# A change to a kernel

A Trainium2 kernel in raw Bass. Each change is traced through the code before it is run; then its result is given, and at the end why.

## The inputs

From the reference program:

~~~python
kernel_name = 'mk_adj_ffn_d1_adj_r2_bff4db'
_drawn_inputs = setup_inputs
def setup_inputs(seed: int=0):
    np.random.seed(seed)
    _w = jnp.asarray
    def _rec_inputs():
        import jax
        import jax.numpy as jnp
        _gk = jax.random.key(seed)
        x = -0.0002928 + 1 * jax.random.normal(jax.random.fold_in(_gk, 1), (64, 128, 128), jnp.float32)
        _w = (1.0 + jnp.arange(128, dtype=jnp.float32)) ** (-0.5)
        _w = _w / _w.mean()
        _pij = jnp.clip(0.03125 * _w[:, None] * _w[None, :], 0.0, 1.0)
        _a = jax.random.uniform(jax.random.fold_in(_gk, 2), (64, 128, 128)) < _pij
        adj = _a.astype(jnp.int32)
        return (x, adj)
    x, adj = _rec_inputs()
    def _L0_gnn_setup():
        import jax, jax.numpy as jnp
        import numpy as np
        ALPHA = 0.2
        NEG_BIG = -9000000000000000.0
        key = jax.random.key(seed)
        k1, k2, k3, k4 = jax.random.split(key, 4)
        B, N, Fin, Fout = (8, 1024, 128, 128)
        h = jax.random.normal(k1, (B, N, Fin), dtype=jnp.float32)
        adj = jax.random.randint(k2, (B, N, N), 0, 2, dtype=jnp.int32)
        gain = 1.414
        limW = gain * np.sqrt(6.0 / (Fin + Fout))
        W = jax.random.uniform(k3, (Fin, Fout), dtype=jnp.float32, minval=-limW, maxval=limW)
        lima = gain * np.sqrt(6.0 / (2 * Fout + 1))
        a = jax.random.uniform(k4, (2 * Fout, 1), dtype=jnp.float32, minval=-lima, maxval=lima)
        return {'h': h, 'adj': adj, 'W': W, 'a': a}
    _L0_gnn_all = _L0_gnn_setup()
    _L0_gnn_in = {k: v for k, v in _L0_gnn_all.items() if k in ('W', 'a')}
    del _L0_gnn_all
    def _L0_ffn_setup():
        import jax, jax.numpy as jnp
        import numpy as np
        D_MODEL = 128
        N_EXPERTS = 16
        HIDDEN = 256
        SCALE = 0.02
        key = jax.random.key(seed)
        ks = jax.random.split(key, 5)
        x = jax.random.normal(ks[0], (4, 4096, D_MODEL), dtype=jnp.float32)
        gate_w = jax.random.normal(ks[1], (D_MODEL, N_EXPERTS), dtype=jnp.float32) * SCALE
        gate_b = jnp.zeros((N_EXPERTS,), dtype=jnp.float32)
        w1 = jax.random.normal(ks[2], (N_EXPERTS, D_MODEL, HIDDEN), dtype=jnp.float32) * SCALE
        w2 = jax.random.normal(ks[3], (N_EXPERTS, D_MODEL, HIDDEN), dtype=jnp.float32) * SCALE
        w3 = jax.random.normal(ks[4], (N_EXPERTS, HIDDEN, D_MODEL), dtype=jnp.float32) * SCALE
        return {'x': x, 'gate_w': gate_w, 'gate_b': gate_b, 'w1': w1, 'w2': w2, 'w3': w3}
    _L0_ffn_all = _L0_ffn_setup()
    _L0_ffn_in = {k: v for k, v in _L0_ffn_all.items() if k in ('gate_w', 'gate_b', 'w1', 'w2', 'w3')}
    del _L0_ffn_all
    return {'x': x, 'adj': adj, 'L0_gnn_W': _L0_gnn_in['W'], 'L0_gnn_a': _L0_gnn_in['a'], 'L0_ffn_gate_w': _L0_ffn_in['gate_w'], 'L0_ffn_gate_b': _L0_ffn_in['gate_b'], 'L0_ffn_w1': _L0_ffn_in['w1'], 'L0_ffn_w2': _L0_ffn_in['w2'], 'L0_ffn_w3': _L0_ffn_in['w3']}
def setup_inputs(seed=0):
    import zlib
    import numpy as np
    out = dict(_drawn_inputs(seed))
    spreads = {'L0_ffn_gate_b': (0.0, 0.8)}
    factors = {'L0_ffn_gate_w': 8.0, 'L0_ffn_w1': 8.0, 'L0_ffn_w2': 8.0, 'L0_ffn_w3': 8.0}
    for name, (base, spread) in spreads.items():
        noise = np.random.default_rng([zlib.crc32(name.encode()), seed]).standard_normal(out[name].shape)
        drawn = base * np.exp(spread * noise) if base else spread * noise
        out[name] = jnp.asarray(drawn.astype(out[name].dtype))
    for name, factor in factors.items():
        out[name] = (out[name] * factor).astype(out[name].dtype)
    return out
~~~

## The kernel

This version passes the check below. Parts that the changes do not touch are left out, as marked.

~~~python
from contextlib import ExitStack
import concourse.bass as bass
from concourse import mybir
F32 = mybir.dt.float32
F32R = mybir.dt.float32r
F16 = mybir.dt.float16
BF16 = mybir.dt.bfloat16
I32 = mybir.dt.int32
U32 = mybir.dt.uint32
ALU = mybir.AluOpType
ACT = mybir.ActivationFunctionType
AX_X = mybir.AxisListType.X
P = 128
EPS = 1e-5
ALPHA = 0.2
NEG_BIG = -9000000000000000.0
def gnn_moe_kernel(nc, x, adj, gnn_w, gnn_a, gate_w, gate_b, w1, w2, w3, out):
    B, N, D = x.shape
    E, _, H = w1.shape
    assert N == P and D == P and H == 2 * P and E == 16
    Q = 4
    GROUPS = B // Q
    A = 4
    TOKENS = B * N
    K = 2
    REGION = TOKENS + P
    assert REGION % P == 0
    NOWHERE = K * TOKENS
    ROW = D + 4
    U = 16
    TILES = -(-(K * TOKENS // P + E - 1) // U) * U
    COUNT_BASE = REGION // P
    rows_dram = nc.dram_tensor("dispatched_rows", [E * REGION + P, ROW], F32).ap()
    result_dram = nc.dram_tensor("expert_results", [K * TOKENS, D], F32).ap()
    ctx = ExitStack()
    with ctx:
        def sb(name, shape, dt):
            return ctx.enter_context(nc.sbuf_tensor(name, shape, dt))
        def sem(name):
            return ctx.enter_context(nc.semaphore(name))
        bank = [ctx.enter_context(nc.psum_tensor(f"bank{i}", [P, 512], F32)) for i in range(8)]
        hT_ps, z_ps, wh_ps, pT_ps, o_ps, h2T_ps, logit_ps, rank_ps = bank
        xT_ps, mlp_ps, gT_ps, y_ps = bank[0:2], bank[2:4], bank[4:6], bank[6:8]
        x_all = sb("x_all", [P, B * D], F32)
        W = 4 * H
        w12_split = sb("w12_split", [P, E * W], F32R)
        w3s = sb("w3s", [P, E * 2 * D], F32)
        ident = sb("ident", [P, P], F32)
        ident_b = sb("ident_b", [P, P], BF16)
        before = sb("before", [P, P], F16)
        ones_h = sb("ones_h", [P, P], F16)
        ones_row = sb("ones_row", [1, P], F32)
        expert_no = sb("expert_no", [P, E], F32)
        dest_all = sb("dest_all", [P, K, B], I32)
# ... lines 55 to 74 left out
        rstd = sb("rstd", [P, 2 * Q], F32)
        shift = sb("shift", [P, 2 * Q], F32)
# ... lines 77 to 88 left out
        pre = sb("pre", [P, Q * D], F32)
        pay = sb("pay", [P, 2, K, Q, ROW], F32)
        h2T = sb("h2T", [P, Q * N], F32)
        logits = sb("logits", [P, Q, E], F32)
        top = sb("top", [P, Q, 8], F32)
        top_i = sb("top_i", [P, Q, 8], U32)
        gap = sb("gap", [P, B], F32)
        chosen = sb("chosen", [P, K, Q, E], F32)
        chosen_h = sb("chosen_h", [P, Q, E], F16)
        group_n = sb("group_n", [P, E], F32)
        count = sb("count", [P, E], F16)
        rank_of = sb("rank_of", [P, K, Q, E], F32)
        pos_f = sb("pos_f", [P, K, Q], F32)
        pos = sb("pos", [P, 2, K, Q], I32)
        gate = sb("gate", [P, K, B], F32)
        exp_gap = sb("exp_gap", [P, B], F32)
# ... lines 105 to 127 left out
        S = 4
# ... lines 129 to 131 left out
        gnn_in = sem("gnn_in")
        gate_in = sem("gate_in")
        adj_in = [sem(f"adj_in{i}") for i in range(A)]
        w12_in = sem("w12_in")
        w3_in = sem("w3_in")
        scattered = [[sem(f"scattered{i}_{k}") for k in range(K)] for i in range(2)]
        filled = sem("filled")
# ... lines 139 to 149 left out
        w12_hi_done = sem("w12_hi_done")
        w12_lo_done = sem("w12_lo_done")
# ... lines 152 to 154 left out
        h_done = sem("h_done")
        hT_done = sem("hT_done")
# ... lines 157 to 173 left out
        logit_done = sem("logit_done")
        chosen_done = sem("chosen_done")
        rank_done = sem("rank_done")
        count_done = sem("count_done")
        pos_done = sem("pos_done")
        ln_done = sem("ln_done")
        rs1_done = sem("rs1_done")
        rs2_done = sem("rs2_done")
        r_done = sem("r_done")
        rstd_done = sem("rstd_done")
        x_stats_done = sem("x_stats_done")
        x2_stats_done = sem("x2_stats_done")
        inv_done = sem("inv_done")
        pre_done = sem("pre_done")
        logit_copied = sem("logit_copied")
        top_done = sem("top_done")
        top_i_done = sem("top_i_done")
        gap_done = sem("gap_done")
        each_chosen = sem("each_chosen")
        group_n_done = sem("group_n_done")
        rank_of_done = sem("rank_of_done")
        pos_f_done = sem("pos_f_done")
        total_done = sem("total_done")
        end_done = sem("end_done")
        tab_step = sem("tab_step")
# ... lines 199 to 216 left out
        def wait(eng, s, value):
            if not isinstance(value, int) or value > 0:
                eng.wait_ge(s, value)
        def wait_apart(eng, *counts):
            if all(isinstance(n, int) for _, n in counts):
                for s, n in counts:
                    wait(eng, s, n)
                return
            counts = [(s, n if isinstance(n, int) else eng.to_reg(n)) for s, n in counts]
            eng.wait_ge(pool_const, 2)
            for s, n in counts:
                wait(eng, s, n)
        def valid(n, end):
            return not isinstance(n, int) or 0 <= n < end
        def iterations(eng, body):
            for it in range(-2, GROUPS + 3):
                body(it, it % 2)
        def tiles(eng, body):
            body(-1, U - 2)
            body(-1, U - 1)
            for j in range(U):
                body(0, j)
            with eng.Fori(1, TILES // U - 1) as trip:
                for j in range(U):
                    body(trip, j)
            for j in range(U):
                body(TILES // U - 1, j)
            for j in range(2):
                body(TILES // U, j)
        def tile_at(trip, j, ahead):
            trip, j = trip + (j + ahead) // U, (j + ahead) % U
            return trip * U + j, trip, j
        def slot_sent(g, slot):
            return 8 * Q * (g - slot)
        def cols(t, g, n=Q * D):
            return t[:, bass.ds(g * n, n)]
        def fill_up(eng, first, end):
            ends = [eng.alloc_register(f"end{e}") for e in range(first, end)]
            eng.wait_ge(end_done, 1)
            eng.reg_load(ends, end_i[0:1, first:end])
            for reg in ends:
                row = eng.snap(reg, donate=True, min_val=0, max_val=E * REGION - P)
                eng.dma_start(rows_dram[bass.ds(row, P), :], zero_rows[:, :]).then_inc(filled, 16)
        block = ctx.enter_context(nc.Block())
        @block.sync
        def _(sp):
            x_v = x.rearrange("b n f -> n b f")
            adj_v = adj.rearrange("b n m -> n b m")
            def load_x(g):
                sp.dma_start(x_all[:, g * Q * D:(g + 1) * Q * D].rearrange("p (q f) -> p q f", q=Q),
                             x_v[:, g * Q:(g + 1) * Q, :]).then_inc(x_in[g % A], 16)
            def load_adj(g):
                wait(sp, mask_done, g - A + 1)
                sp.dma_start(adj_s[:, g % A, :].rearrange("p (q m) -> p q m", q=Q),
                             adj_v[:, g * Q:(g + 1) * Q, :]).then_inc(adj_in[g % A], 16)
            def load_weights(e):
                for k, w in enumerate((w1, w2)):
                    sp.dma_start(w12_split[:, e * W + (2 + k) * H:e * W + (3 + k) * H].bitcast(F32),
                                 w[e, :, :]).then_inc(w12_in, 16)
                sp.dma_start(w3s[:, e * (2 * D):(e + 1) * (2 * D)].rearrange("p (c d) -> p c d", c=2),
                             w3[e, :, :].rearrange("(c p) d -> p c d", c=2)).then_inc(w3_in, 16)
            load_x(0)
            sp.dma_start(gw[:, :], gnn_w).then_inc(gnn_in, 16)
            sp.dma_start(a_col[:, :], gnn_a.rearrange("(k f) o -> f (k o)", k=2),
                         allow_slow_non_contiguous=True).then_inc(gnn_in, 16)
            load_adj(0)
            load_x(1)
# ... lines 284 to 302 left out
            def first_row(trip, j):
                return sp.value_load(table_r[j:j + 1, bass.ds(trip, 1)], min_val=0, max_val=E * REGION)
            def load_rows(first, trip, j):
                wait(sp, y_out[j], trip * 16)
                sp.dma_start(rows[:, j, :], rows_dram[bass.ds(first, P), :]).then_inc(rows_in[j], 16)
            AHEAD = 3
# ... lines 309 to 321 left out
            def load_res(g, s):
                wait(sp, sum_done, g - S + 1)
                for k in range(K):
                    sp.dma_start(res[:, s, k, :].rearrange("p (q d) -> p q d", q=Q),
                                 res_v[:, k, bass.ds(g * Q, Q), :]).then_inc(res_in[s][k], 16)
            for s in range(S):
                load_res(s, s)
# ... lines 329 to 333 left out
        def _(pool):
            nc.gpsimd.memset(ident[:, :], 0.0)
            nc.gpsimd.memset(ones_h[:, :], 1.0)
            nc.gpsimd.memset(before[:, :], 1.0).then_inc(pool_const, 1)
            pool.wait_ge(pool_const, 1)
            nc.gpsimd.affine_select(out=ident[:, :], in_=ident[:, :], compare_op=ALU.not_equal, fill=1.0,
                                    base=0, pattern=[[-1, P]], channel_multiplier=1)
            nc.gpsimd.affine_select(out=before[:, :], in_=before[:, :], compare_op=ALU.is_gt, fill=0.0,
                                    base=0, pattern=[[1, P]], channel_multiplier=-1)
            nc.gpsimd.iota(expert_no[:, :], [[1, E]], base=0, channel_multiplier=0,
                           allow_small_or_imprecise_dtypes=True)
            nc.gpsimd.iota(tile_no[:, :], [[1, U]], base=0, channel_multiplier=U,
                           allow_small_or_imprecise_dtypes=True)
            nc.gpsimd.iota(dest_all[:, :, :], [[TOKENS, K], [N, B]], base=0, channel_multiplier=1)
            nc.gpsimd.iota(count[:, :], [[COUNT_BASE, E]], base=0, channel_multiplier=0,
                           allow_small_or_imprecise_dtypes=True).then_inc(pool_const, 1)
            def scatter(g, slot):
                wait_apart(pool, (pos_done, g + 1),
                           (pay1_done, g + 1))
                for k in range(K):
                    for q in range(Q):
                        nc.gpsimd.indirect_dma_start(
                            out=rows_dram, out_offset=bass.IndirectOffsetOnAxis(
                                ap=pos[:, slot, k, q:q + 1].bitcast(U32), axis=0),
                            in_=pay[:, slot, k, q, :], in_offset=None,
                        ).then_inc(scattered[slot][k], 16)
            with pool.Fori(0, GROUPS // 2) as pair:
                scatter(pair * 2, 0)
                scatter(pair * 2 + 1, 1)
            def send_y(trip, j):
                wait_apart(pool, (y_copied, trip * U + (j + 1)))
                nc.gpsimd.indirect_dma_start(
                    out=result_dram, out_offset=bass.IndirectOffsetOnAxis(
                        ap=rows[:, j, D:D + 1].bitcast(U32), axis=0),
                    in_=y[:, j, :], in_offset=None, bounds_check=NOWHERE - 1, oob_is_err=False,
                ).then_inc(y_out[j], 16)
            with pool.Fori(0, TILES // U) as trip:
                for j in range(U):
                    send_y(trip, j)
            with pool.Fori(0, GROUPS // S) as trip:
                for s in range(S):
                    g = trip * S + s
                    pool.wait_ge(gated[0], g + 1)
                    nc.gpsimd.tensor_tensor(cols(x_all, g), cols(x_all, g), res[:, s, 0, :], ALU.add)\
                        .then_inc(first_added, 1)
        @block.tensor
        def _(pe):
            pe.wait_ge(pool_const, 2)
            pe.wait_ge(gnn_in, 32)
            nc.tensor.transpose(hT_ps[:, 0:P], gw[:, :], ident[:, :]).then_inc(gwT_done, 1)
            pe.wait_ge(gwT_copied, 1)
            pe.wait_ge(a_spread, 1)
            for k in range(2):
                last = nc.tensor.matmul(z_ps[:, k * P:(k + 1) * P], gwT[:, :], a_rep[:, k, :], start=True, stop=True)
            last.then_inc(wa_done, 1)
            pe.wait_ge(wa_copied, 1)
            def body(it, s):
                g = it
                if valid(g, GROUPS):
                    pe.wait_ge(h_done, g + 1)
                    wait(pe, hT_copied, g)
                    for q in range(Q):
                        last = nc.tensor.transpose(hT_ps[:, q * N:(q + 1) * N], h[:, q * D:(q + 1) * D], ident[:, :])
                    last.then_inc(hT_done, 1)
                g = it - 2
                if valid(g, GROUPS):
# ... lines 400 to 427 left out
                if valid(g, GROUPS):
# ... lines 429 to 432 left out
                    nc.tensor.matmul(z_ps[:, :], ident_b[:, :], mask[:, s, :], start=False, stop=True,
                                     skip_group_check=True).then_inc(z_done, 1)
                g = it - 3
                if valid(g, GROUPS):
                    if isinstance(g, int) and g == 0:
                        pe.wait_ge(gate_in, 16 * (1 + Q))
                    pe.wait_ge(h2T_copied, g + 1)
                    wait(pe, logit_copied, g)
                    nc.tensor.matmul(logit_ps[:, 0:Q * E], ones_row[:, :], bias_row[:, :, :], start=True, stop=False,
                                     skip_group_check=True)
                    for q in range(Q):
# ... lines 444 to 452 left out
                    last.then_inc(wh_done, 1)
                g = it - 3
                if valid(g, GROUPS):
                    pe.wait_ge(chosen_done, g + 1)
                    wait(pe, count_done, g)
                    wait(pe, rank_of_done, g)
                    nc.tensor.matmul(rank_ps[:, 0:Q * E], before[:, :], chosen_h[:, :, :], start=True, stop=False,
                                     skip_group_check=True)
                    nc.tensor.matmul(rank_ps[:, 0:Q * E], ones_h[:, :], count[:, :].unsqueeze(1).to_broadcast([P, Q, E]),
                                     start=False, stop=False, skip_group_check=True)
                    for r in range(1, Q):
                        last = nc.tensor.matmul(rank_ps[:, r * E:Q * E], ones_h[:, :], chosen_h[:, 0:Q - r, :],
                                                start=False, stop=(r == Q - 1), skip_group_check=True)
                    last.then_inc(rank_done, 1)
            iterations(pe, body)
            pe.wait_ge(count_done, GROUPS)
            pe.wait_ge(pos_done, GROUPS)
            nc.tensor.matmul(rank_ps[:, 0:E], ones_h[:, :], count[:, :], start=True, stop=True).then_inc(total_done, 1)
            pe.wait_ge(tab_done, 1)
            for k in range(2):
                last = nc.tensor.transpose(logit_ps[0:U, k * P:(k + 1) * P], tab3[:, k, :], ident[:, :])
            last.then_inc(tabT_done, 1)
            pe.wait_ge(table_done, 1)
            pe.wait_ge(w12_lo_done, E)
            pe.wait_ge(w3_in, 16 * E)
            expert_reg = [pe.alloc_register(f"expert{j}") for j in range(U)]
            expert = {}
            def load_expert(trip, j):
                pe.reg_load(expert_reg[j], table_e[j:j + 1, bass.ds(trip, 1)])
            def read_expert(j):
                expert[j] = pe.snap(expert_reg[j], min_val=0, max_val=E - 1)
            load_expert(0, 0)
            def tile(trip, j):
                n, tr, m = tile_at(trip, j, 2)
                if valid(n, TILES):
                    pe.wait_ge(rows_in[m], tr * 16 + 16)
                    nc.tensor.transpose(xT_ps[m % 2][:, 0:P], rows[:, m, 0:D], ident[:, :]).then_inc(xT_done, 1)
                n, tr, m = tile_at(trip, j, -2)
                if valid(n, TILES):
                    if j < 3:
                        read_expert(m)
                    w = w3s[:, bass.ds(expert[m] * (2 * D), 2 * D)]
                    pe.wait_ge(hidT_copied, n + 1)
                    wait(pe, y_copied, n - 1)
                    for c in range(2):
                        last = nc.tensor.matmul(y_ps[m % 2][:, 0:D], hidT[:, m % 2, c * P:(c + 1) * P],
                                                w[:, c * D:(c + 1) * D], start=(c == 0), stop=(c == 1))
                    last.then_inc(y_done, 1)
                n, tr, m = tile_at(trip, j, -1)
                if valid(n, TILES):
                    pe.wait_ge(hid_done, n + 1)
                    for c in range(2):
                        last = nc.tensor.transpose(gT_ps[m % 2][:, c * P:(c + 1) * P],
                                                   hid[:, m % 2, c * P:(c + 1) * P], ident[:, :])
                    last.then_inc(hidT_done, 1)
                n, tr, m = tile_at(trip, j, 1)
                if valid(n, TILES):
                    read_expert(m)
                    w = w12_split[:, bass.ds(expert[m] * W, W)]
                    pe.wait_ge(xT_lo_done, n + 1)
                    for k, (rows_part, w_part) in enumerate(((xT_hi, 0), (xT_lo, 0), (xT_hi, 2 * H))):
                        last = nc.tensor.matmul(mlp_ps[m % 2][:, :], rows_part[:, m % 2, :], w[:, w_part:w_part + 2 * H],
                                                start=(k == 0), stop=(k == 2))
                    last.then_inc(mlp_done, 1)
                n, tr, m = tile_at(trip, j, 2)
                if valid(n, TILES) and not (isinstance(n, int) and n == 0):
                    load_expert(tr, m)
            tiles(pe, tile)
        @block.scalar
        def _(act):
# ... lines 523 to 527 left out
            def body(it, s):
                g = it
                if valid(g, GROUPS):
                    act.wait_ge(hT_done, g + 1)
                    wait(act, wh_done, g)
                    nc.scalar.activation(hT[:, :], hT_ps[:, :], ACT.Copy).then_inc(hT_copied, 1)
                g = it - 1
                if valid(g, GROUPS):
                    act.wait_ge(e_done, g + 1)
                    wait(act, pT_done, g)
                    for q in range(Q):
                        last = nc.scalar.activation(prob[:, q * N:(q + 1) * N], neg_e[:, q * N:(q + 1) * N], ACT.Exp,
                                                    bias=neg_max[:, 1 - s, q:q + 1], scale=-1.0,
                                                    accum_out=row_sum[:, 1 - s, q:q + 1])
                    last.then_inc(prob_done, 1)
                g = it - 2
                if valid(g, GROUPS):
                    act.wait_ge(v_done, g + 1)
                    wait(act, x2_done, g)
                    nc.scalar.activation(exp_v[:, :], v1m[:, :], ACT.Exp, bias=ones_e[:, 0:1]).then_inc(exp_done, 1)
                g = it - 3
                if valid(g, GROUPS):
                    act.wait_ge(h2T_done, g + 1)
                    wait(act, logit_done, g)
                    nc.scalar.activation(h2T[:, :], h2T_ps[:, :], ACT.Copy).then_inc(h2T_copied, 1)
                g = it - 1
                if valid(g, GROUPS):
                    act.wait_ge(pT_done, g + 1)
                    wait(act, o_done, g)
                    nc.scalar.activation(probT[:, :], pT_ps[:, :], ACT.Copy).then_inc(pT_copied, 1)
                g = it
                if valid(g, GROUPS):
                    act.wait_ge(z_done, g + 1)
                    wait(act, e_done, g)
                    nc.scalar.activation(relu_z[:, :], z_ps[:, :], ACT.Relu, scale=1 / ALPHA - 1).then_inc(relu_done, 1)
                if valid(it + 2, GROUPS) or valid(it - 2, GROUPS):
                    act.wait_ge(stats_done, it + 3)
                    nc.scalar.activation(lnv[:, :], mv[:, :, 1], ACT.Ln, bias=eps_col[:, 0:1]).then_inc(ln_done, 1)
                    act.wait_ge(ln_done, it + 3)
                    nc.scalar.activation(rs0[:, :], lnv[:, :], ACT.Exp, scale=-0.5).then_inc(rs_done, 1)
                g = it
                if valid(g, GROUPS):
                    act.wait_ge(wh_done, g + 1)
                    wait(act, o_done, g - 1)
                    nc.scalar.activation(wh[:, s, :], wh_ps[:, :], ACT.Copy, bias=-1.0).then_inc(wh_copied, 1)
                g = it - 2
                if valid(g, GROUPS):
                    counts = [(rstd_done, g + 5)]
                    if not isinstance(g, int) or g >= 2:
                        counts += [(scattered[s][0], slot_sent(g, s))]
                    wait_apart(act, *counts)
                    for q in range(Q):
                        last = nc.scalar.activation(pay[:, s, 0, q, 0:D], x_all[:, bass.ds(g * (Q * D) + q * D, D)],
                                                    ACT.Identity, bias=shift[:, q:q + 1], scale=rstd[:, q:q + 1])
                    last.then_inc(pay0_done, 1)
            iterations(act, body)
            act.wait_ge(w12_in, 32 * E)
            for e in range(E):
                nc.scalar.activation(w12_split[:, e * W:e * W + 2 * H],
                                     w12_split[:, e * W + 2 * H:(e + 1) * W].bitcast(F32), ACT.Copy).then_inc(w12_hi_done, 1)
            act.wait_ge(gap_done, GROUPS)
            nc.scalar.activation(exp_gap[:, :], gap[:, :], ACT.Exp).then_inc(gap_exp, 1)
            fill_up(act, E // 2, E)
            nc.scalar.preload_act_table_set("silu_and_others")
            def tile(trip, j):
                n, tr, m = tile_at(trip, j, 0)
                if valid(n, TILES):
                    act.wait_ge(mlp_done, n + 1)
                    wait(act, hid_done, n - 1)
                    nc.scalar.activation(silu[:, m % 2, :], mlp_ps[m % 2][:, 0:H], ACT.Silu).then_inc(silu_done, 1)
                n, tr, m = tile_at(trip, j, 2)
                if valid(n, TILES):
                    act.wait_ge(xT_done, n + 1)
                    wait(act, mlp_done, n - 1)
                    nc.scalar.activation(xT_hi[:, m % 2, :], xT_ps[m % 2][:, 0:P], ACT.Copy).then_inc(xT_hi_done, 1)
                n, tr, m = tile_at(trip, j, -2)
                if valid(n, TILES):
                    act.wait_ge(y_done, n + 1)
                    wait(act, y_out[m], tr * 16)
                    nc.scalar.activation(y[:, m, :], y_ps[m % 2][:, 0:D], ACT.Copy).then_inc(y_copied, 1)
# ... lines 608 to 614 left out
        def _(dve):
# ... lines 616 to 629 left out
            def body(it, s):
# ... lines 631 to 644 left out
                if valid(m, GROUPS):
                    dve.wait_ge(adj_in[m % A], m // A * 16 + 16)
                    wait(dve, z_done, m - 1)
                    nc.vector.tensor_scalar(mask[:, 1 - s, :], adj_s[:, m % A, :], 0, NEG_BIG, ALU.is_le, ALU.mult)\
                        .then_inc(mask_done, 1)
                    dve.wait_ge(rstd_done, m + 1)
                    wait(dve, hT_done, m)
                    for q in range(Q):
                        last = nc.vector.tensor_scalar(h[:, q * D:(q + 1) * D],
                                                       x_all[:, m * (Q * D) + q * D:m * (Q * D) + (q + 1) * D],
                                                       rstd[:, Q + q:Q + q + 1], shift[:, Q + q:Q + q + 1],
                                                       ALU.mult, ALU.add)
                    last.then_inc(h_done, 1)
                if valid(g, GROUPS):
                    dve.wait_ge(v_done, g + 1)
                    nc.vector.scalar_tensor_tensor(pre[:, :], v1m[:, :], -1.0, xg, ALU.max, ALU.add).then_inc(pre_done, 1)
                g = it - 3
                if valid(g, GROUPS):
# ... lines 663 to 700 left out
                g = it - 3
                if valid(g, GROUPS):
                    dve.wait_ge(logit_done, g + 1)
                    nc.vector.tensor_copy(logits[:, :, :], logit_ps[:, 0:Q * E]).then_inc(logit_copied, 1)
                    wait_apart(dve, (logit_copied, g + 1))
                    for q in range(Q):
                        last = nc.vector.max(top[:, q, :], logits[:, q, :])
                    last.then_inc(top_done, 1)
                    wait_apart(dve, (top_done, g + 1))
                    for q in range(Q):
                        last = nc.vector.max_index(top_i[:, q, :], top[:, q, :], logits[:, q, :])
                    last.then_inc(top_i_done, 1)
                if newton:
                    dve.wait_ge(rs_done, it + 3)
                    nc.vector.scalar_tensor_tensor(rs1[:, :], mv[:, :, 1], EPS, rs0[:, :], ALU.add, ALU.mult)\
                        .then_inc(rs1_done, 1)
                if valid(g, GROUPS):
                    dve.wait_ge(top_i_done, g + 1)
                    nc.vector.tensor_tensor(
                        chosen[:, :, :, :],
# ... lines 721 to 730 left out
                if newton:
                    dve.wait_ge(rs2_done, it + 3)
                    wait(dve, pay0_done, it - 2)
                    if valid(it + 1, GROUPS):
                        wait(dve, h_done, it + 2)
                    nc.vector.scalar_tensor_tensor(rstd[:, :], rs2[:, :], 1.5, rs0[:, :], ALU.add, ALU.mult)\
                        .then_inc(r_done, 1)
                if valid(g, GROUPS):
                    dve.wait_ge(each_chosen, g + 1)
                    wait(dve, rank_done, g)
                    nc.vector.tensor_tensor(chosen_h[:, :, :], chosen[:, 0, :, :], chosen[:, 1, :, :], ALU.add)\
                        .then_inc(chosen_done, 1)
                if newton:
                    dve.wait_ge(r_done, it + 3)
                    nc.vector.scalar_tensor_tensor(shift[:, :], mv[:, :, 0], -1.0, rstd[:, :], ALU.mult, ALU.mult)\
                        .then_inc(rstd_done, 1)
                if valid(g, GROUPS):
                    dve.wait_ge(chosen_done, g + 1)
                    nc.vector.tensor_reduce(group_n[:, :], chosen_h[:, :, :].rearrange("p q e -> p e q"),
                                            AX_X, ALU.add).then_inc(group_n_done, 1)
                g = it
                if valid(g, GROUPS):
                    wait_apart(dve, (relu_done, g + 1),
# ... lines 754 to 756 left out
                            neg_e[:, q * N:(q + 1) * N], z_ps[:, q * N:(q + 1) * N], relu_z[:, q * N:(q + 1) * N],
                            -ALPHA, 3.0e38, ALU.add, ALU.min, neg_max[:, s, q:q + 1])
                    last.then_inc(e_done, 1)
                g = it - 3
                if valid(g, GROUPS):
                    dve.wait_ge(rank_done, g + 1)
                    nc.vector.tensor_tensor(
                        rank_of[:, :, :, :],
                        rank_ps[:, 0:Q * E].rearrange("p (q e) -> p q e", q=Q).unsqueeze(1).to_broadcast([P, K, Q, E]),
                        chosen[:, :, :, :], ALU.mult).then_inc(rank_of_done, 1)
                    dve.wait_ge(group_n_done, g + 1)
                    nc.vector.tensor_tensor(count[:, :], count[:, :], group_n[:, :], ALU.add).then_inc(count_done, 1)
                    dve.wait_ge(rank_of_done, g + 1)
                    nc.vector.tensor_reduce(pos_f[:, :, :], rank_of[:, :, :, :], AX_X, ALU.add).then_inc(pos_f_done, 1)
                    dve.wait_ge(pos_f_done, g + 1)
                    nc.vector.tensor_copy(pos[:, 1 - s, :, :], pos_f[:, :, :]).then_inc(pos_done, 1)
            iterations(dve, body)
            dve.wait_ge(total_done, 1)
            nc.vector.tensor_copy(end_i[:, :], rank_ps[:, 0:E]).then_inc(end_done, 1)
            nc.vector.scalar_tensor_tensor(cnt_i[:, :], rank_ps[:, 0:E], float(P - 1), region_no[:, :],
                                           ALU.add, ALU.subtract).then_inc(tab_step, 1)
            dve.wait_ge(tab_step, 1)
            nc.vector.tensor_scalar(ntile_i[:, :], cnt_i[:, :], 7, None, ALU.arith_shift_right).then_inc(tab_step, 1)
# ... lines 780 to 802 left out
            nc.vector.tensor_copy(table_e[:, :], logit_ps[0:U, 0:P])
            nc.vector.tensor_copy(table_r[:, :], logit_ps[0:U, P:2 * P]).then_inc(table_done, 1)
            dve.wait_ge(gap_exp, 1)
            nc.vector.tensor_scalar(gden[:, :], exp_gap[:, :], 1.0, None, ALU.add).then_inc(gate_step, 1)
            dve.wait_ge(gate_step, 1)
            nc.vector.reciprocal(gate[:, 0, :], gden[:, :]).then_inc(gate_step, 1)
            dve.wait_ge(gate_step, 2)
            nc.vector.tensor_tensor(gate[:, 1, :], exp_gap[:, :], gate[:, 0, :], ALU.mult).then_inc(gate_step, 1)
            for e in range(E):
                dve.wait_ge(w12_hi_done, e + 1)
                lo = w12_split[:, e * W + 2 * H:(e + 1) * W]
                nc.vector.tensor_tensor(lo, lo.bitcast(F32), w12_split[:, e * W:e * W + 2 * H].bitcast(F32),
                                        ALU.subtract).then_inc(w12_lo_done, 1)
            def tile(trip, j):
                n, tr, m = tile_at(trip, j, 0)
                if valid(n, TILES):
                    dve.wait_ge(silu_done, n + 1)
                    wait(dve, hidT_done, n - 1)
                    nc.vector.tensor_tensor(hid[:, m % 2, :], silu[:, m % 2, :], mlp_ps[m % 2][:, H:2 * H], ALU.mult)\
                        .then_inc(hid_done, 1)
                n, tr, m = tile_at(trip, j, -1)
                if valid(n, TILES):
                    dve.wait_ge(hidT_done, n + 1)
                    wait(dve, y_done, n - 1)
                    nc.vector.tensor_copy(hidT[:, m % 2, :], gT_ps[m % 2][:, 0:H]).then_inc(hidT_copied, 1)
                n, tr, m = tile_at(trip, j, 2)
                if valid(n, TILES):
                    dve.wait_ge(xT_hi_done, n + 1)
                    nc.vector.tensor_tensor(xT_lo[:, m % 2, :], xT_ps[m % 2][:, 0:P], xT_hi[:, m % 2, :].bitcast(F32),
                                            ALU.subtract).then_inc(xT_lo_done, 1)
            tiles(dve, tile)
            dve.wait_ge(gate_step, 3)
            def gate_result(trip, s, k):
                dve.wait_ge(res_in[s][k], trip * 16 + 16)
                r = res[:, s, k, :].rearrange("p (q d) -> p q d", q=Q)
                nc.vector.tensor_tensor(r, r, gate[:, k, bass.ds((trip * S + s) * Q, Q)].unsqueeze(2).to_broadcast([P, Q, D]),
                                        ALU.mult).then_inc(gated[k], 1)
            def add_second(g, s):
                dve.wait_ge(first_added, g + 1)
                dve.wait_ge(gated[1], g + 1)
                nc.vector.tensor_tensor(cols(x_all, g), cols(x_all, g), res[:, s, 1, :], ALU.add).then_inc(sum_done, 1)
# ... lines 844 to 854 left out
_INS = ["x", "adj", "L0_gnn_W", "L0_gnn_a", "L0_ffn_gate_w", "L0_ffn_gate_b", "L0_ffn_w1", "L0_ffn_w2", "L0_ffn_w3"]
def kernel(**inputs):
# ... lines 857 to 861 left out
    for name in _INS:
        a = np.ascontiguousarray(inputs[name])
        arrays[f"in_{name}"] = a
        args.append(nc.dram_tensor(f"in_{name}", a.shape, mybir.dt.from_np(a.dtype), kind="ExternalInput").ap())
    x = arrays["in_x"]
    args.append(nc.dram_tensor("out", x.shape, mybir.dt.from_np(x.dtype), kind="ExternalOutput").ap())
# ... lines 868 to 871 left out
~~~

## The check

Each version is built for the chip and then run in the instruction-level simulator with its race detector on. The run must end, and the outputs must be finite and agree with the reference within bounds. A version can fail by a data race, a semaphore race, a deadlock, NaN or inf, wrong values, a read of memory that it has not written, or a refusal by the build. The simulator fills memory that was never written with NaN and refuses most reads of bytes that still belong to an earlier tile.

## Change 1, to the kernel above

~~~diff
--- before.py
+++ after.py
@@ -21,6 +21,7 @@
     Q = 4
     GROUPS = B // Q
     A = 4
+    H_EARLY = 3
     TOKENS = B * N
     K = 2
     REGION = TOKENS + P
@@ -48,6 +49,7 @@
         ident = sb("ident", [P, P], F32)
         ident_b = sb("ident_b", [P, P], BF16)
         before = sb("before", [P, P], F16)
+        after = sb("after", [P, P], F16)
         ones_h = sb("ones_h", [P, P], F16)
         ones_row = sb("ones_row", [1, P], F32)
         expert_no = sb("expert_no", [P, E], F32)
@@ -89,16 +91,13 @@
         pre = sb("pre", [P, Q * D], F32)
         pay = sb("pay", [P, 2, K, Q, ROW], F32)
         h2T = sb("h2T", [P, Q * N], F32)
-        logits = sb("logits", [P, Q, E], F32)
         top = sb("top", [P, Q, 8], F32)
         top_i = sb("top_i", [P, Q, 8], U32)
         gap = sb("gap", [P, B], F32)
         chosen = sb("chosen", [P, K, Q, E], F32)
-        chosen_h = sb("chosen_h", [P, Q, E], F16)
-        group_n = sb("group_n", [P, E], F32)
+        chosen_h = sb("chosen_h", [P, 2, Q, E], F16)
         count = sb("count", [P, E], F16)
         rank_of = sb("rank_of", [P, K, Q, E], F32)
-        pos_f = sb("pos_f", [P, K, Q], F32)
         pos = sb("pos", [P, 2, K, Q], I32)
         gate = sb("gate", [P, K, B], F32)
         exp_gap = sb("exp_gap", [P, B], F32)
@@ -174,7 +173,6 @@
         logit_done = sem("logit_done")
         chosen_done = sem("chosen_done")
         rank_done = sem("rank_done")
-        count_done = sem("count_done")
         pos_done = sem("pos_done")
         ln_done = sem("ln_done")
         rs1_done = sem("rs1_done")
@@ -185,14 +183,11 @@
         x2_stats_done = sem("x2_stats_done")
         inv_done = sem("inv_done")
         pre_done = sem("pre_done")
-        logit_copied = sem("logit_copied")
         top_done = sem("top_done")
         top_i_done = sem("top_i_done")
         gap_done = sem("gap_done")
         each_chosen = sem("each_chosen")
-        group_n_done = sem("group_n_done")
         rank_of_done = sem("rank_of_done")
-        pos_f_done = sem("pos_f_done")
         total_done = sem("total_done")
         end_done = sem("end_done")
         tab_step = sem("tab_step")
@@ -334,12 +329,15 @@
         def _(pool):
             nc.gpsimd.memset(ident[:, :], 0.0)
             nc.gpsimd.memset(ones_h[:, :], 1.0)
+            nc.gpsimd.memset(after[:, :], 1.0)
             nc.gpsimd.memset(before[:, :], 1.0).then_inc(pool_const, 1)
             pool.wait_ge(pool_const, 1)
             nc.gpsimd.affine_select(out=ident[:, :], in_=ident[:, :], compare_op=ALU.not_equal, fill=1.0,
                                     base=0, pattern=[[-1, P]], channel_multiplier=1)
             nc.gpsimd.affine_select(out=before[:, :], in_=before[:, :], compare_op=ALU.is_gt, fill=0.0,
                                     base=0, pattern=[[1, P]], channel_multiplier=-1)
+            nc.gpsimd.affine_select(out=after[:, :], in_=after[:, :], compare_op=ALU.is_ge, fill=0.0,
+                                    base=0, pattern=[[-1, P]], channel_multiplier=1)
             nc.gpsimd.iota(expert_no[:, :], [[1, E]], base=0, channel_multiplier=0,
                            allow_small_or_imprecise_dtypes=True)
             nc.gpsimd.iota(tile_no[:, :], [[1, U]], base=0, channel_multiplier=U,
@@ -387,6 +385,14 @@
                 last = nc.tensor.matmul(z_ps[:, k * P:(k + 1) * P], gwT[:, :], a_rep[:, k, :], start=True, stop=True)
             last.then_inc(wa_done, 1)
             pe.wait_ge(wa_copied, 1)
+            def rest_of_group(g):
+                pe.wait_ge(rank_of_done, g + 1)
+                last = nc.tensor.matmul(rank_ps[:, 0:Q * E], after[:, :], chosen_h[:, g % 2, :, :], start=False, stop=False,
+                                        skip_group_check=True)
+                for r in range(1, Q):
+                    last = nc.tensor.matmul(rank_ps[:, 0:(Q - r) * E], ones_h[:, :], chosen_h[:, g % 2, r:Q, :],
+                                            start=False, stop=(r == Q - 1), skip_group_check=True)
+                return last
             def body(it, s):
                 g = it
                 if valid(g, GROUPS):
@@ -437,7 +443,7 @@
                     if isinstance(g, int) and g == 0:
                         pe.wait_ge(gate_in, 16 * (1 + Q))
                     pe.wait_ge(h2T_copied, g + 1)
-                    wait(pe, logit_copied, g)
+                    wait(pe, top_i_done, g)
                     nc.tensor.matmul(logit_ps[:, 0:Q * E], ones_row[:, :], bias_row[:, :, :], start=True, stop=False,
                                      skip_group_check=True)
                     for q in range(Q):
@@ -453,21 +459,21 @@
                     last.then_inc(wh_done, 1)
                 g = it - 3
                 if valid(g, GROUPS):
+                    if g == 0:
+                        nc.tensor.matmul(rank_ps[:, 0:Q * E], ones_h[:, :],
+                                         count[:, :].unsqueeze(1).to_broadcast([P, Q, E]),
+                                         start=True, stop=False, skip_group_check=True)
+                    else:
+                        rest_of_group(g - 1)
                     pe.wait_ge(chosen_done, g + 1)
-                    wait(pe, count_done, g)
-                    wait(pe, rank_of_done, g)
-                    nc.tensor.matmul(rank_ps[:, 0:Q * E], before[:, :], chosen_h[:, :, :], start=True, stop=False,
+                    nc.tensor.matmul(rank_ps[:, 0:Q * E], before[:, :], chosen_h[:, g % 2, :, :], start=False, stop=False,
                                      skip_group_check=True)
-                    nc.tensor.matmul(rank_ps[:, 0:Q * E], ones_h[:, :], count[:, :].unsqueeze(1).to_broadcast([P, Q, E]),
-                                     start=False, stop=False, skip_group_check=True)
                     for r in range(1, Q):
-                        last = nc.tensor.matmul(rank_ps[:, r * E:Q * E], ones_h[:, :], chosen_h[:, 0:Q - r, :],
+                        last = nc.tensor.matmul(rank_ps[:, r * E:Q * E], ones_h[:, :], chosen_h[:, g % 2, 0:Q - r, :],
                                                 start=False, stop=(r == Q - 1), skip_group_check=True)
                     last.then_inc(rank_done, 1)
             iterations(pe, body)
-            pe.wait_ge(count_done, GROUPS)
-            pe.wait_ge(pos_done, GROUPS)
-            nc.tensor.matmul(rank_ps[:, 0:E], ones_h[:, :], count[:, :], start=True, stop=True).then_inc(total_done, 1)
+            rest_of_group(GROUPS - 1).then_inc(total_done, 1)
             pe.wait_ge(tab_done, 1)
             for k in range(2):
                 last = nc.tensor.transpose(logit_ps[0:U, k * P:(k + 1) * P], tab3[:, k, :], ident[:, :])
@@ -550,6 +556,15 @@
                     act.wait_ge(h2T_done, g + 1)
                     wait(act, logit_done, g)
                     nc.scalar.activation(h2T[:, :], h2T_ps[:, :], ACT.Copy).then_inc(h2T_copied, 1)
+                g = it + 1
+                if H_EARLY <= g < GROUPS:
+                    wait_apart(act, (rstd_done, g + 1),
+                               (hT_done, g))
+                    for q in range(Q):
+                        last = nc.scalar.activation(h[:, q * D:(q + 1) * D], x_all[:, bass.ds(g * (Q * D) + q * D, D)],
+                                                    ACT.Identity, bias=shift[:, Q + q:Q + q + 1],
+                                                    scale=rstd[:, Q + q:Q + q + 1])
+                    last.then_inc(h_done, 1)
                 g = it - 1
                 if valid(g, GROUPS):
                     act.wait_ge(pT_done, g + 1)
@@ -565,6 +580,11 @@
                     nc.scalar.activation(lnv[:, :], mv[:, :, 1], ACT.Ln, bias=eps_col[:, 0:1]).then_inc(ln_done, 1)
                     act.wait_ge(ln_done, it + 3)
                     nc.scalar.activation(rs0[:, :], lnv[:, :], ACT.Exp, scale=-0.5).then_inc(rs_done, 1)
+                e = it - 3
+                if valid(e, E):
+                    act.wait_ge(w12_in, 32 * E if e == E - 1 else 32 * (e + 1))
+                    nc.scalar.activation(w12_split[:, e * W:e * W + 2 * H],
+                                         w12_split[:, e * W + 2 * H:(e + 1) * W].bitcast(F32), ACT.Copy).then_inc(w12_hi_done, 1)
                 g = it
                 if valid(g, GROUPS):
                     act.wait_ge(wh_done, g + 1)
@@ -581,10 +601,6 @@
                                                     ACT.Identity, bias=shift[:, q:q + 1], scale=rstd[:, q:q + 1])
                     last.then_inc(pay0_done, 1)
             iterations(act, body)
-            act.wait_ge(w12_in, 32 * E)
-            for e in range(E):
-                nc.scalar.activation(w12_split[:, e * W:e * W + 2 * H],
-                                     w12_split[:, e * W + 2 * H:(e + 1) * W].bitcast(F32), ACT.Copy).then_inc(w12_hi_done, 1)
             act.wait_ge(gap_done, GROUPS)
             nc.scalar.activation(exp_gap[:, :], gap[:, :], ACT.Exp).then_inc(gap_exp, 1)
             fill_up(act, E // 2, E)
@@ -647,14 +663,16 @@
                     wait(dve, z_done, m - 1)
                     nc.vector.tensor_scalar(mask[:, 1 - s, :], adj_s[:, m % A, :], 0, NEG_BIG, ALU.is_le, ALU.mult)\
                         .then_inc(mask_done, 1)
-                    dve.wait_ge(rstd_done, m + 1)
-                    wait(dve, hT_done, m)
-                    for q in range(Q):
+                    if m < H_EARLY:
+                        dve.wait_ge(rstd_done, m + 1)
+                        wait(dve, hT_done, m)
+                    for q in range(Q if m < H_EARLY else 0):
                         last = nc.vector.tensor_scalar(h[:, q * D:(q + 1) * D],
                                                        x_all[:, m * (Q * D) + q * D:m * (Q * D) + (q + 1) * D],
                                                        rstd[:, Q + q:Q + q + 1], shift[:, Q + q:Q + q + 1],
                                                        ALU.mult, ALU.add)
-                    last.then_inc(h_done, 1)
+                    if m < H_EARLY:
+                        last.then_inc(h_done, 1)
                 if valid(g, GROUPS):
                     dve.wait_ge(v_done, g + 1)
                     nc.vector.scalar_tensor_tensor(pre[:, :], v1m[:, :], -1.0, xg, ALU.max, ALU.add).then_inc(pre_done, 1)
@@ -701,14 +719,12 @@
                 g = it - 3
                 if valid(g, GROUPS):
                     dve.wait_ge(logit_done, g + 1)
-                    nc.vector.tensor_copy(logits[:, :, :], logit_ps[:, 0:Q * E]).then_inc(logit_copied, 1)
-                    wait_apart(dve, (logit_copied, g + 1))
-                    for q in range(Q):
-                        last = nc.vector.max(top[:, q, :], logits[:, q, :])
+                    for q in range(Q):
+                        last = nc.vector.max(top[:, q, :], logit_ps[:, q * E:(q + 1) * E])
                     last.then_inc(top_done, 1)
                     wait_apart(dve, (top_done, g + 1))
                     for q in range(Q):
-                        last = nc.vector.max_index(top_i[:, q, :], top[:, q, :], logits[:, q, :])
+                        last = nc.vector.max_index(top_i[:, q, :], top[:, q, :], logit_ps[:, q * E:(q + 1) * E])
                     last.then_inc(top_i_done, 1)
                 if newton:
                     dve.wait_ge(rs_done, it + 3)
@@ -738,16 +754,12 @@
                 if valid(g, GROUPS):
                     dve.wait_ge(each_chosen, g + 1)
                     wait(dve, rank_done, g)
-                    nc.vector.tensor_tensor(chosen_h[:, :, :], chosen[:, 0, :, :], chosen[:, 1, :, :], ALU.add)\
+                    nc.vector.tensor_tensor(chosen_h[:, g % 2, :, :], chosen[:, 0, :, :], chosen[:, 1, :, :], ALU.add)\
                         .then_inc(chosen_done, 1)
                 if newton:
                     dve.wait_ge(r_done, it + 3)
                     nc.vector.scalar_tensor_tensor(shift[:, :], mv[:, :, 0], -1.0, rstd[:, :], ALU.mult, ALU.mult)\
                         .then_inc(rstd_done, 1)
-                if valid(g, GROUPS):
-                    dve.wait_ge(chosen_done, g + 1)
-                    nc.vector.tensor_reduce(group_n[:, :], chosen_h[:, :, :].rearrange("p q e -> p e q"),
-                                            AX_X, ALU.add).then_inc(group_n_done, 1)
                 g = it
                 if valid(g, GROUPS):
                     wait_apart(dve, (relu_done, g + 1),
@@ -757,6 +769,12 @@
                             neg_e[:, q * N:(q + 1) * N], z_ps[:, q * N:(q + 1) * N], relu_z[:, q * N:(q + 1) * N],
                             -ALPHA, 3.0e38, ALU.add, ALU.min, neg_max[:, s, q:q + 1])
                     last.then_inc(e_done, 1)
+                e = it - 3
+                if valid(e, E):
+                    dve.wait_ge(w12_hi_done, e + 1)
+                    lo = w12_split[:, e * W + 2 * H:(e + 1) * W]
+                    nc.vector.tensor_tensor(lo, lo.bitcast(F32), w12_split[:, e * W:e * W + 2 * H].bitcast(F32),
+                                            ALU.subtract).then_inc(w12_lo_done, 1)
                 g = it - 3
                 if valid(g, GROUPS):
                     dve.wait_ge(rank_done, g + 1)
@@ -764,12 +782,8 @@
                         rank_of[:, :, :, :],
                         rank_ps[:, 0:Q * E].rearrange("p (q e) -> p q e", q=Q).unsqueeze(1).to_broadcast([P, K, Q, E]),
                         chosen[:, :, :, :], ALU.mult).then_inc(rank_of_done, 1)
-                    dve.wait_ge(group_n_done, g + 1)
-                    nc.vector.tensor_tensor(count[:, :], count[:, :], group_n[:, :], ALU.add).then_inc(count_done, 1)
                     dve.wait_ge(rank_of_done, g + 1)
-                    nc.vector.tensor_reduce(pos_f[:, :, :], rank_of[:, :, :, :], AX_X, ALU.add).then_inc(pos_f_done, 1)
-                    dve.wait_ge(pos_f_done, g + 1)
-                    nc.vector.tensor_copy(pos[:, 1 - s, :, :], pos_f[:, :, :]).then_inc(pos_done, 1)
+                    nc.vector.tensor_reduce(pos[:, 1 - s, :, :], rank_of[:, :, :, :], AX_X, ALU.add).then_inc(pos_done, 1)
             iterations(dve, body)
             dve.wait_ge(total_done, 1)
             nc.vector.tensor_copy(end_i[:, :], rank_ps[:, 0:E]).then_inc(end_done, 1)
@@ -808,11 +822,6 @@
             nc.vector.reciprocal(gate[:, 0, :], gden[:, :]).then_inc(gate_step, 1)
             dve.wait_ge(gate_step, 2)
             nc.vector.tensor_tensor(gate[:, 1, :], exp_gap[:, :], gate[:, 0, :], ALU.mult).then_inc(gate_step, 1)
-            for e in range(E):
-                dve.wait_ge(w12_hi_done, e + 1)
-                lo = w12_split[:, e * W + 2 * H:(e + 1) * W]
-                nc.vector.tensor_tensor(lo, lo.bitcast(F32), w12_split[:, e * W:e * W + 2 * H].bitcast(F32),
-                                        ALU.subtract).then_inc(w12_lo_done, 1)
             def tile(trip, j):
                 n, tr, m = tile_at(trip, j, 0)
                 if valid(n, TILES):
~~~

### Trace

1. The diff in order.
 - `H_EARLY = 3`. New SBUF `after` [P, P] F16. `logits`, `group_n` and `pos_f` go. `chosen_h` gains a slot dimension of 2.
 - Semaphores `count_done`, `logit_copied`, `group_n_done` and `pos_f_done` go.
 - Pool: memset and affine_select on `after`.
 - PE: `rest_of_group`. The logit matmul waits on `top_i_done`. `rank_ps` becomes one running accumulation, and the end waits on `count_done` and `pos_done` go.
 - ACT: writes `h` for groups from 3, and makes the `w12_split` high parts inside the loop with partial waits on `w12_in`.
 - DVE: `h` only for m < 3, max and max_index read `logit_ps`, `chosen_h[:, g % 2]`, `w12_split` low parts inside the loop, and the reduce writes I32 `pos` directly.

2. Space. `after` adds 256 bytes per partition and `chosen_h` adds 128. `logits` (256), `group_n` (64) and `pos_f` (32) leave. Net growth is 32 bytes, which is small.

3. `after`: is it complete before PE reads it? It is memset before the `pool_const` increment to 1. The select runs after `pool.wait_ge(pool_const, 1)`, and the last iota on the same engine raises 2, which PE awaits. Its select stands between the select of `before` and the iota of `count`, and each core touches only its own partitions.

4. Rank arithmetic. `before[k, m]` is 1 for m - k > 0, and `after[k, m]` is 1 for k - m >= 0, so together they are all ones.
 - Group 0: the start matmul puts 128 * 65 * e = 8320e (REGION * e) in each of four columns blocks. The count values reach 975, exact in F16.
 - The prefix part adds `before` plus earlier q. `rest_of_group(0)` adds `after` plus later q: r=1 covers blocks 0..2 from chosen 1..3, r=3 covers block 0 from chosen 3. Every block then holds base plus the whole group total.
 - Group 7 and group 15 repeat that. After `rest_of_group(15)`, `rank_ps[:, 0:E]` equals the old final product. Only group 0 has `start=True`, so later matmuls find the written bits set and add. Values are right.

5. `rank_ps` ordering. PE g=1 waits `rank_of_done` 1, so DVE has finished reading the bank. DVE g=1 reads after `rank_done` 2. At the end PE waits `rank_of_done` 16 and DVE waits `total_done`. The removed `pos_done` wait guarded nothing in PSUM now, because `pos` is reduced from `rank_of`.

6. `chosen_h` slots. DVE g=2 writes slot 0 after `rank_done` 2. That increment sits behind `rest_of_group(0)`, the last reader of slot 0, and matmuls complete in program order per the Trainium skill's TensorE page. While `rest_of_group(1)` reads slot 1, the write goes to slot 0.

7. `logit_ps`. max and max_index each take one PSUM tensor, with `top` in SBUF. max_index waits `top_done`, and PE overwrites only after `top_i_done` g. The four `max` calls follow `logit_done`. No collision remains between PE and DVE.

8. `h` split. ACT at it=2 takes g=3, waits `rstd_done` 4 and `hT_done` 3. DVE did m=0,1,2 at it=-1,0,1, and its rstd write at it=1 waits `h_done` 3, so DVE's increments precede ACT's. At it=2 DVE's rstd write waits `h_done` 4, given by ACT, before either `rstd` or `shift` is rewritten. At it=14 the last group 15 behaves the same. PE hT for group it needs ACT's work of trip it-1, so no cycle arises.

9. I32 output of the reduce: integral values, 4-byte output; exact far below 2^24. Scatter awaits `pos_done`. `rank_of` is rewritten a trip later on the same in-order engine, with many waits between. Whether the builder objects to an integer sum output is not stated by the Trainium skill.

10. Weights in the loop. ACT trips 3..18 give e=0..15, and GROUPS + 3 = 19 ends the range, so all 16 are covered. ACT writes the high half, DVE waits `w12_hi_done` e+1, and PE waits `w12_lo_done` 16.

11. Who satisfies the new `w12_in` wait? The writer is `load_weights(e)`: two DMAs, `.then_inc(w12_in, 16)` each, all sixteen experts on one semaphore. The old reader waited for 32 * 16 = 512, the full total, which only complete landing can meet. The new reader waits 32 at e=0, 64 at e=1, 256 at e=7. With expert 0's and expert 1's DMAs in flight together, 32 can be made of partial increments from four DMAs. The Trainium skill's DMA page says exactly this about two DMAs in flight sharing one semaphore, and that completion is not FIFO on an issuing engine. ACT then may read `w12_split` columns of expert 0 that are still being written.

12. Does pacing of SP close it? `load_weights` contains no wait. The calls are in lines partly left out. The printed pacing is `wait(sp, mask_done, g - A + 1)` in `load_adj`. At DVE trip it, `mask_done` it+2 follows low part e = it-4, hence ACT's wait for 32 * (it-3). Thus `load_adj(g)` implies a wait for at most 32 * (g-8). The last, g=15, proves only 7 experts landed, so this can order issue for expert 7 at the latest, while experts 8..15 have nothing printed between them. Also expert 1 would have to be issued behind g=9. Prompt prefetch defeats that.

13. Deadlock side: if every weight load followed the last `load_adj`, DVE would stop at it=3 with `mask_done` 5 while `load_adj(9)` needs 6. The unseen call order decides this; loads placed early or interleaved avoid it.

14. Weighing. Rank rewrite, PSUM reads, `h` split and slots all hold. The partial counts on `w12_in` are met by different increments, whereas every other staged stream here (`x_in`, `adj_in`, `rows_in`, `res_in`) has one semaphore per slot. The forecast is a semaphore race at the first partial `w12_in` wait; a hang through load order is second.

Verdict before the run: it fails with a semaphore race (chance of passing: 10 in 100).

### Result

The version was refused by the build.

~~~text
ValueError: Not accumulating in float32! This might be a precision bug. Fix or silence `with nc.allow_low_precision(reason=...):`
  line 630, in gnn_moe_kernel: @block.vector
  line 787, in _: iterations(dve, body)
  line 228, in iterations: body(it, it % 2)
  line 786, in body: nc.vector.tensor_reduce(pos[:, 1 - s, :, :], rank_of[:, :, :, :], AX_X, ALU.add).then_inc(pos_done, 1)
~~~

## Trying a fix

The message refuses a sum that is not accumulated in float32. Its line 786 is the vector engine's `tensor_reduce(pos[:, 1 - s, :, :], rank_of[:, :, :, :], AX_X, ALU.add)`; 787 and 228 only lead to that body. `rank_of` is F32, but `pos` is declared I32, so the change made an integer tile the output of an add reduction. Before it, the reduction wrote the F32 tile `pos_f` and a separate `tensor_copy` converted the sums to I32. Step 9 left this question open. A repair has to supply a float32 destination for the sum and a conversion ordered after it. `pos` itself must stay integer, because `scatter` reads it as row offsets. No other printed reduction that the change adds has an integer output.

~~~diff
--- before.py
+++ after.py
@@ -99,4 +99,5 @@
         count = sb("count", [P, E], F16)
         rank_of = sb("rank_of", [P, K, Q, E], F32)
+        pos_f = sb("pos_f", [P, K, Q], F32)
         pos = sb("pos", [P, 2, K, Q], I32)
         gate = sb("gate", [P, K, B], F32)
@@ -189,4 +190,5 @@
         each_chosen = sem("each_chosen")
         rank_of_done = sem("rank_of_done")
+        pos_f_done = sem("pos_f_done")
         total_done = sem("total_done")
         end_done = sem("end_done")
@@ -784,5 +786,7 @@
                         chosen[:, :, :, :], ALU.mult).then_inc(rank_of_done, 1)
                     dve.wait_ge(rank_of_done, g + 1)
-                    nc.vector.tensor_reduce(pos[:, 1 - s, :, :], rank_of[:, :, :, :], AX_X, ALU.add).then_inc(pos_done, 1)
+                    nc.vector.tensor_reduce(pos_f[:, :, :], rank_of[:, :, :, :], AX_X, ALU.add).then_inc(pos_f_done, 1)
+                    dve.wait_ge(pos_f_done, g + 1)
+                    nc.vector.tensor_copy(pos[:, 1 - s, :, :], pos_f[:, :, :]).then_inc(pos_done, 1)
             iterations(dve, body)
             dve.wait_ge(total_done, 1)
~~~

The reduction again ends in float32, the copy waits for `pos_f_done` at g + 1, and `pos_done` still rises once per group, after the I32 write. `pos_f` costs 32 bytes per partition, and one semaphore returns. The refusal came before any simulation, so it may have hidden a second fault: the partial waits on `w12_in`, which all sixteen experts' loads share. Unless left-out lines order those loads, a semaphore race there is the likelier outcome. Chance of passing: 32 in 100.

The patched version failed with a semaphore race.

~~~text
SemaphoreRace: Activation (I-4691) waits for semaphore $110 w12_in >= 384, which can be met by SP (I-136) (incremented it to 368), SP (I-137) (incremented it to 384) and also by SP (I-148) (incremented it to 496), SP (I-149) (incremented it to 512): on hardware the wait may pass after either.
~~~

### A second try, on top of the first

The first fault is gone: the kernel builds, and a fault that the refusal hid now shows, the one of steps 11 and 12. The activation engine waits for `w12_in` >= 384, which is 32 * 12, so e = 11. The two `.then_inc(w12_in, 16)` of `load_weights` bring 352 to 368 and 384 for expert 11, and 496 and 512 for expert 15. The named increments of expert 15 are ordered neither after the wait nor after the counted ones, so they can stand in for expert 11's. Replacing the old wait for the full total by `32 * (e + 1)` set this off. A repair needs counts that only one expert's loads can meet. One semaphore per expert gives that at every trip; waiting for 512 earlier would undo the early split and could deadlock.

~~~diff
--- before.py
+++ after.py
@@ -133,5 +133,5 @@
         gate_in = sem("gate_in")
         adj_in = [sem(f"adj_in{i}") for i in range(A)]
-        w12_in = sem("w12_in")
+        w12_in = [sem(f"w12_in{e}") for e in range(E)]
         w3_in = sem("w3_in")
         scattered = [[sem(f"scattered{i}_{k}") for k in range(K)] for i in range(2)]
@@ -270,5 +270,5 @@
                 for k, w in enumerate((w1, w2)):
                     sp.dma_start(w12_split[:, e * W + (2 + k) * H:e * W + (3 + k) * H].bitcast(F32),
-                                 w[e, :, :]).then_inc(w12_in, 16)
+                                 w[e, :, :]).then_inc(w12_in[e], 16)
                 sp.dma_start(w3s[:, e * (2 * D):(e + 1) * (2 * D)].rearrange("p (c d) -> p c d", c=2),
                              w3[e, :, :].rearrange("(c p) d -> p c d", c=2)).then_inc(w3_in, 16)
@@ -585,5 +585,5 @@
                 e = it - 3
                 if valid(e, E):
-                    act.wait_ge(w12_in, 32 * E if e == E - 1 else 32 * (e + 1))
+                    act.wait_ge(w12_in[e], 32)
                     nc.scalar.activation(w12_split[:, e * W:e * W + 2 * H],
                                          w12_split[:, e * W + 2 * H:(e + 1) * W].bitcast(F32), ACT.Copy).then_inc(w12_hi_done, 1)
~~~

Each `w12_in[e]` receives exactly two increments of 16, and 32 is its full total, so no other DMA can meet the wait. Fifteen more semaphores are allocated; with `w12_in` at 110 before, the limit is likely kept. The main risks are a left-out line that uses `w12_in` as one semaphore and a further hidden fault. The previous run reached the wait of expert 11, which speaks against an early deadlock. Chance of passing: 80 in 100.

The patched version passed the check.

The run confirms both cures together: the F32 sum with its copy, and a wait for 32 that only expert e's two loads can meet; it was not run on a chip. The patch gives up the direct I32 reduction but keeps the early weight split. "A repair needs counts that only one expert's loads can meet" is too strong: ordering the loads behind the waits would also do. "A repair has to supply a float32 destination for the sum" is too strong as well: the message also offers `nc.allow_low_precision(reason=...)`, which silences the refusal and was not tried. `w3_in` stays shared soundly, being awaited at its full total. That no left-out line uses `w12_in` as one semaphore was a guess, which the run bore out.

## Why change 1 failed

The builder's own message is the source of the first rule: an add reduction must end in a float32 tile, however small and integral its sums, unless the code silences the refusal with `nc.allow_low_precision(reason=...)`. Before the change the F32 tile `pos_f` met it. The second rule concerns a shared count: a partial total proves one load if the other loads' increments are ordered after the wait, or after the counted increments, and the increments of expert 15 that the report names were ordered after neither. The old wait for the full total of 512 needed no such order.

On a chip. The build refuses this version, so no program exists and nothing reaches a chip.

The trace in hindsight. Step 9 stopped short. It looked at the right line and asked about the right property, whether the builder objects to an integer sum output, then left it open and gave it no weight. The check's list of failures ends with "a refusal by the build", and the diff shows an F32 output replaced by an I32 one under `ALU.add`. The removed `group_n` and `pos_f` showed that the printed add reductions had kept F32 outputs. A build refusal comes before any race, so step 14 and the verdict named the wrong failure for this version.

Steps 11 and 12 did find a real second fault, which the refusal hid and the first try's run then showed. The report came at the wait of expert 11, not at the first partial wait that step 14 forecast; it lies within experts 8..15, where step 12 saw nothing printed to order the loads.

To carry over. When a change folds a copy into the reduction before it, compare the dtype of the new output with the old one: a `tensor_reduce` with `ALU.add` into a non-float32 tile is refused by this builder even when every value is an exact integer, unless `nc.allow_low_precision` silences it. When a wait for a full total is split into partial ones, give each part that is awaited its own semaphore, as the two loads of one expert share one here, or show that the later increments are ordered after the wait or after the increments it counted.
